# A change to a kernel

A Trainium2 kernel in raw Bass for eight cores. Each change is traced through the code before it is run; then its result is given, and at the end why.

## The inputs

From the reference program:

~~~python
kernel_name = 'mk_prb_d1_jaxref_1024_3d6b6d'
def setup_inputs(seed: int = 0):
    np.random.seed(seed)
    _w = jnp.asarray
    def _L0_attn_setup():
        import jax, jax.numpy as jnp
        import numpy as np
        D_K = 128
        key = jax.random.key(seed)
        ks = jax.random.split(key, 5)
        B, T, D = (4, 2048, 1024)
        scale = 0.02
        return {'x': jax.random.normal(ks[0], (B, T, D), dtype=jnp.float32), 'Wq': jax.random.normal(ks[1], (D, D_K), dtype=jnp.float32) * scale, 'Wk': jax.random.normal(ks[2], (D, D_K), dtype=jnp.float32) * scale, 'Wv': jax.random.normal(ks[3], (D, D_K), dtype=jnp.float32) * scale, 'Wo': jax.random.normal(ks[4], (D_K, D), dtype=jnp.float32) * scale}
    _L0_attn_in = _L0_attn_setup()
    def _L0_ffn_setup():
        import jax, jax.numpy as jnp
        import numpy as np
        B, S, D_MODEL, D_FF = (4, 2048, 1024, 4096)
        def _quantum_transform(hidden, theta, w_real, w_imag):
            imag = w_imag * jnp.sin(theta + hidden * 0.1)
            quantum_phase = jnp.cos(theta) * w_real + jnp.sin(theta) * w_imag
            return hidden + quantum_phase * imag * 0.1
        key = jax.random.key(seed)
        ks = jax.random.split(key, 8)
        return {'x': jax.random.normal(ks[0], (B, S, D_MODEL), dtype=jnp.float32), 'W1': jax.random.normal(ks[1], (D_MODEL, D_FF), dtype=jnp.float32) * (1.0 / np.sqrt(D_MODEL)), 'b1': jnp.zeros((D_FF,), dtype=jnp.float32), 'quantum_phases': jax.random.normal(ks[2], (D_FF,), dtype=jnp.float32) * (2.0 * np.pi), 'quantum_weights_real': jax.random.normal(ks[3], (D_FF,), dtype=jnp.float32) * 0.1, 'quantum_weights_imag': jax.random.normal(ks[4], (D_FF,), dtype=jnp.float32) * 0.1, 'W2': jax.random.normal(ks[5], (D_FF, D_MODEL), dtype=jnp.float32) * (1.0 / np.sqrt(D_FF)), 'b2': jnp.zeros((D_MODEL,), dtype=jnp.float32)}
    _L0_ffn_in = _L0_ffn_setup()
    _d = {
        "L0_attn_x": _L0_attn_in["x"],
        "L0_attn_Wq": _L0_attn_in["Wq"],
        "L0_attn_Wk": _L0_attn_in["Wk"],
        "L0_attn_Wv": _L0_attn_in["Wv"],
        "L0_attn_Wo": _L0_attn_in["Wo"],
        "L0_ffn_W1": _L0_ffn_in["W1"],
        "L0_ffn_b1": _L0_ffn_in["b1"],
        "L0_ffn_quantum_phases": _L0_ffn_in["quantum_phases"],
        "L0_ffn_quantum_weights_real": _L0_ffn_in["quantum_weights_real"],
        "L0_ffn_quantum_weights_imag": _L0_ffn_in["quantum_weights_imag"],
        "L0_ffn_W2": _L0_ffn_in["W2"],
        "L0_ffn_b2": _L0_ffn_in["b2"],
    }
    _x0 = _d["L0_attn_x"]
    _d["L0_attn_x"] = jax.random.normal(jax.random.fold_in(jax.random.key(seed), 1), (16, 2048, 1024), dtype=_x0.dtype)
    del _x0
    return _d
~~~

## The kernel

This version passes the check below. Parts that the changes do not touch are left out, as marked.

~~~python
import math
import numpy as np
import ml_dtypes
from contextlib import ExitStack
import concourse.bass as bass
import concourse.mybir as mybir
from concourse.bass_utils import run_bass_kernel_spmd
F32 = mybir.dt.float32
BF16 = mybir.dt.bfloat16
AF = mybir.ActivationFunctionType
ALU = mybir.AluOpType
AX = mybir.AxisListType
NCORE = 8
T = 2048
D = 1024
DK = 128
DFF = 4096
NSEQ = 2
NTOK = NSEQ * T
NCD = D // 128
NCF = DFF // 128
GT = 256
NG = NTOK // GT
GPS = T // GT
QSCALE = float(DK) ** -0.5
LNEPS = 1e-5
LAG = 5
NRB = 12
XBAR = 4
WARM = 140
VMASK = 6
RELU_ACT = 16
HEAD = 4
NWIDE = 8
PIECES = (1,) * 20 + (2,) * 6
G0 = 4
NSUP = (NG - G0) // 2
HALF = NCF // 2
S0 = G0 * NCF
NW = S0 + NSUP * NCF
SEND = S0 + 2 * NCF * NSUP
NRING = 5
STAGED_AT = 55
KEPT_AT = 104
PLAIN_AT = 86
NPIECE = len(PIECES)
FIRST = [sum(PIECES[:p]) for p in range(NPIECE)]
PIECE_OF = [p for p in range(NPIECE) for _ in range(PIECES[p])]
MAGIC = 1.5 * 2.0 ** 23
PI_HI = 3.140625
PI_LO = math.pi - PI_HI
UNITS = [(0, c) for c in range(HEAD)]
# ... lines 53 to 57 left out
NU = len(UNITS)
UNIT_OF = {gc: u for u, gc in enumerate(UNITS)}
LAST_UNIT = {g: UNIT_OF[g, NCF - 1] if g < G0 else S0 + NCF * ((g - G0) // 2 + 1) - 1
             for g in range(NG)}
PASSES = [(g, a, b) for a, b in ((0, 6), (6, 12), (12, 18), (18, 25), (25, 32))
          for g in range(2)]
PASSES += [(g, 0, NCF) for g in range(2, G0)]
TURNS = [(UNIT_OF[g, c], c == a, c == b - 1, b == NCF)
         for g, a, b in PASSES for c in range(a, b)]
QK_AT = {20: 0, 28: 1, 37: 2}
QK_AT.update({32 * (g - 1) + 3: g for g in range(XBAR - 1, NG)})
VV_AT = {slot + (1 if g < XBAR else 8): g for slot, g in QK_AT.items()}
LOGITS_AT, PROBS_T_AT, MOVE_AT, EXP_AT, PV_AT = {}, {}, {}, {}, {}
LOAD_AT, STATS_AT, NORM_AT, TRANS_AT, RES_LOAD_AT, B2_AT, WO_AT = {}, {}, {}, {}, {}, {}, {}
LAGS = {}
def n_keys(J):
    return (J % 16 + 1) * 128
def n_seg(J):
    return (J % 16) // 4 + 1
def seg_w(J, si):
    return min(n_keys(J) - si * 512, 512)
def usual_lag(slot):
    return 9 if slot < 62 else LAG
# ... lines 81 to 136 left out
TURNS_AT = second_turns()
PASS_START = [sum(b - a for _, a, b in PASSES[:p]) for p in range(11)]
WO_AFTER = {PASS_START[6] + 2: 0, PASS_START[7] + 2: 1}
# ... lines 140 to 154 left out
TURN_DONE, BANK_DONE, EVICTED = count_turns()
TURN_CALL = {n: ns[-1] for slot in TURNS_AT for ns in TURNS_AT[slot] for n in ns}
PASS_OF_TURN = [p for p, (g, a, b) in enumerate(PASSES) for _ in range(a, b)]
PASS_LAST = [sum(b - a for _, a, b in PASSES[:p + 1]) - 1 for p in range(len(PASSES))]
def ring_of_acts():
    free, buf, given = [(i, None) for i in range(NRB)], {}, {}
    for slot in range(NU + 4):
        done = {HEAD - 1: range(0, HEAD - 1)}.get(slot, range(slot - 1, slot))
        for u in done:
            if 0 <= u < NU and slot >= HEAD - 1:
                buf[u], given[u] = free.pop(0)
        for ns in TURNS_AT.get(slot, []):
            for n in ns:
                free.append((buf[TURNS[n][0]], ns[-1]))
    return buf, given
RB_OF, RB_GIVEN = ring_of_acts()
def on_act(u):
    return (4 <= u < RELU_ACT and u % 2 == 0) or u >= STAGED_AT + 1
ACT_RELUS = [u for u in range(NW) if on_act(u)]
DVE_RELUS = [u for u in range(NU) if not on_act(u)]
RELU_NO = {u: i + 1 for us in (ACT_RELUS, DVE_RELUS) for i, u in enumerate(us)}
# ... lines 176 to 193 left out
LN_BUF, RES_BUF = tiles_in_memory()
RES_X = {t: t for t in range(4)}
RES_X.update({t: RES_BUF[t][0] for t in RES_BUF})
def numbered(keys):
    return {key: i + 1 for i, key in enumerate(keys)}
LOGITS_NO = numbered(LOGITS_AT[s] for s in sorted(LOGITS_AT))
PROBS_T_NO = numbered(key for s in sorted(PROBS_T_AT) for key in PROBS_T_AT[s])
# ... lines 201 to 215 left out
LN_LAND, RES_LAND = count_loads()
def count_stores():
    n, at = [0] * 5, {}
    for tile in range(2 * G0):
        n[RES_X[tile]] += 1
        at[tile] = n[RES_X[tile]]
    return at, n
STORE_NO, STORES = count_stores()
# ... lines 224 to 226 left out
    def attention(slot):
        if slot in QK_AT:
            uses.append(("qk", QK_AT[slot]))
        if slot in VV_AT:
            uses.append(("vv", VV_AT[slot]))
        if slot in LOGITS_AT:
            uses.append(("logits",) + LOGITS_AT[slot])
        for key in PROBS_T_AT.get(slot, []):
            uses.append(("probs_t",) + key)
        if slot in PV_AT:
            uses.append(("pv", PV_AT[slot]))
# ... lines 238 to 245 left out
    before = {key: uses[n - 2] if n >= 2 else None for n, key in enumerate(uses)}
    return bank, before
A_BANK, A_BEFORE = banks_of_attention()
CHAINS = (3, 6, 4, 2, 5, 7, 1)
PIPE = {(s, m): (7 * s + j) % 2 for s in range(NSUP) for j, m in enumerate(CHAINS)}
OUT_OF = {3: ((0, 1, 1), (1, 1, 1)), 6: ((1, 1, 1),), 4: ((1, 0, 1), (0, 0, 1)),
          2: ((1, 0, 1), (1, 1, -1)), 5: ((0, 1, 1), (0, 0, -1)), 7: ((0, 0, 1),),
          1: ((1, 1, 1), (0, 0, 1))}
LAST_OF = {m: "o" if m in (6, 2, 5, 7) else HALF - 1 for m in CHAINS}
SUM_OF = {6: ("21", "11", -1), 2: ("21", "22", 1), 5: ("11", "12", 1), 7: ("12", "22", -1),
          1: ("11", "22", 1)}
LHS_OF = {3: "11", 4: "22", 6: "z6", 2: "21", 5: "z5", 7: "12", 1: "11"}
# ... lines 258 to 272 left out
def start_of(s, c):
    return S0 + 2 * (NCF * s + c)
def ready(s, m, c):
    if c == "o":
        return start_of(s, 0) + (45 if m in (6, 2) else 13)
    if m == 3:
        return start_of(s, c) + 6
    if m == 4:
        return start_of(s, HALF + c) + 6
    return start_of(s, (0 if m == 6 else HALF) + c // 2 * 2 + 1) + 8
LAST_OUT = {(1, 0): 2, (0, 1): 5, (1, 1): 1, (0, 0): 1}
def items_in_time():
# ... lines 285 to 288 left out
    def may_go(s, m, c, tiles):
        j = 7 * s + CHAINS.index(m)
        return ready(s, m, c) <= slot and (c != 0 or empty.get(j - 2, 0) <= slot)
    def chain_ends(s, m, tiles):
        to = slot
# ... lines 294 to 316 left out
ITEM_LIST = [(slot, item) for slot in sorted(ITEMS_AT) for item in ITEMS_AT[slot]]
ITEM_NO, ITEM_SLOT = {}, {}
for _n, (_slot, _item) in enumerate(ITEM_LIST):
    ITEM_NO[_item[:3]], ITEM_SLOT[_item[:3]] = _n + 1, _slot
TILE_NO = {item[:3] + (t,): (n + 1, slot) for n, (slot, item) in enumerate(ITEM_LIST)
           for t in item[3]}
FIRST_SLOT = {}
for _slot, _item in ITEM_LIST:
    FIRST_SLOT.setdefault(_item[:3], _slot)
LAST_SLOT = max(ITEMS_AT) + 8
SUMS_AT = {}
# ... lines 328 to 332 left out
SUM_NO = numbered(key for slot in sorted(SUMS_AT) for key in SUMS_AT[slot])
PLAIN_OUTS = len(EVICTED)
OUT_NO = {key: PLAIN_OUTS + n for key, n in
          numbered(key for slot in sorted(OUTS_AT) for key in OUTS_AT[slot]).items()}
OUTS_OF = {(s, t, r, h): sorted((k for k in OUT_NO if k[0] == s and k[2:5] == (t, r, h)),
                                key=OUT_NO.get)
           for s in range(NSUP) for t in range(2) for r in range(2) for h in range(2)}
QUARTERS = [(t, r, h) for r, h in ((0, 1), (1, 1), (1, 0), (0, 0)) for t in range(2)]
# ... lines 341 to 344 left out
LATE = (1,)
# ... lines 346 to 361 left out
RING_PLACE, RING_AT = blocks_of_weights()
TAIL_AT = {}
# ... lines 364 to 367 left out
BUILDS_AT = {}
# ... lines 369 to 373 left out
BUILD_NO = numbered(key for slot in sorted(BUILDS_AT) for key in BUILDS_AT[slot])
NBUILD = len(BUILD_NO)
NSTAGE = 5
STAGE_OF = [n % NSTAGE if n < 25 else (0, 1, 2, 4)[(n - 25) % 4] for n in range(2 * HALF)]
STAGE_USES = [STAGE_OF.count(i) for i in range(NSTAGE)]
STAGE_TURN = [STAGE_OF[:n].count(STAGE_OF[n]) for n in range(2 * HALF)]
# ... lines 380 to 413 left out
XN_COL = NCF * D
RB_AT = XN_COL + 3 * NCD * GT
STACK = RB_AT + NRB * GT + 512
GRANULE, GIVEN, MOST = granules()
R_X = (2, 5, 1, 4)
R_BEFORE = (5, None, 6, 7)
def build_nc():
    nc = bass.Bass("TRN2", target_bir_lowering=False)
    def dram(name, shape, dt=F32, kind="ExternalInput"):
        return nc.dram_tensor(name, shape, dt, kind=kind).ap()
# ... lines 424 to 434 left out
    with ExitStack() as ctx:
        def sbuf(name, shape, dt=F32):
            return ctx.enter_context(nc.sbuf_tensor(name, shape, dt))
        def psum(name, shape, dt=F32):
            return ctx.enter_context(nc.psum_tensor(name, shape, dt))
        def sem(name):
            return ctx.enter_context(nc.semaphore(name))
        W1_sb = sbuf("W1_sb", [128, NCD * DFF], BF16)
        stack = sbuf("stack", [128, STACK], BF16)
        W2_sb = stack[:, 0:NCF * D]
        Wqkv_sb = sbuf("Wqkv_sb", [128, 3 * NCD * DK], BF16)
        Wq_sb, Wk_sb, Wv_sb = (Wqkv_sb[:, i * NCD * DK:(i + 1) * NCD * DK]
# ... lines 447 to 454 left out
        X = [sbuf(f"X{i}", [128, D])[:] for i in range(5)]
# ... lines 456 to 461 left out
        Q_fm = sbuf("Q_fm", [128, GT], BF16)
        K_fm = sbuf("K_fm", [128, T], BF16)
        V_tm = sbuf("V_tm", [128, T], BF16)
        lg = sbuf("lg", [128, T])
        pr = sbuf("pr", [128, T], BF16)
        pT = sbuf("pT", [128, T], BF16)
        diag = sbuf("diag", [128, 128], BF16)
        o_fm = [sbuf(f"o_fm{i}", [128, GT], BF16)[:] for i in range(3)]
        rb = [stack[:, RB_AT + i * GT:RB_AT + (i + 1) * GT] for i in range(NRB)]
        ss2 = sbuf("ss2", [128, 2 * GT], BF16)
        ss = [ss2[:, i * GT:(i + 1) * GT] for i in range(2)]
        u22 = sbuf("u22", [128, 2 * GT])
        u2 = [u22[:, i * GT:(i + 1) * GT] for i in range(2)]
        ss_wide = [ss2[:], stack[:, SS_COL:SS_COL + 2 * GT]]
        u2_wide = [u22[:], stack[:, U2_COL:U2_COL + 4 * GT].bitcast(F32)]
        b2_sb = stack[:, B2_COL:B2_COL + 2 * D].bitcast(F32)
        WoS_sb = stack[:, WOS_COL:WOS_COL + 512]
        bn = [sbuf(f"bn{i}", [128, 12]) for i in range(2)]
        mv4 = sbuf("mv4", [128, 4])
        rs4 = sbuf("rs4", [128, 4])
        mv = [mv4[:, 2 * i:2 * i + 2] for i in range(2)]
        rs = [rs4[:, 2 * i:2 * i + 2] for i in range(2)]
        mx = sbuf("mx", [128, 8])
        sm4 = sbuf("sm4", [128, 4])
        sm = [sm4[:, 2 * i:2 * i + 2] for i in range(2)]
        psO = [psum(f"psO{i}", [128, 512]) for i in range(4)]
        psW = [psum(f"psW{i}", [128, 512]) for i in range(2)]
        psA = [psum(f"psA{i}", [128, 512]) for i in range(2)]
        s_ones = sem("s_ones")
        s_angle = sem("s_angle")
        s_trig = sem("s_trig")
        s_phase = sem("s_phase")
        s_first = sem("s_first")
        s_second = sem("s_second")
        s_tr = sem("s_tr")
        s_qk = sem("s_qk")
        s_vv = sem("s_vv")
        s_logits = sem("s_logits")
        s_prt = sem("s_prt")
        s_pv = sem("s_pv")
        s_wo = sem("s_wo")
        s_sin = sem("s_sin")
        s_relu_act = sem("s_relu_act")
        s_relu_dve = sem("s_relu_dve")
        s_k = sem("s_k")
        s_v = sem("s_v")
        s_exp = sem("s_exp")
        s_pt = sem("s_pt")
        s_o = sem("s_o")
        s_xn_act = sem("s_xn_act")
        s_xn_dve = sem("s_xn_dve")
        s_u = sem("s_u")
        s_stats = sem("s_stats")
        s_eps = sem("s_eps")
        s_pow = sem("s_pow")
        s_norm = sem("s_norm")
        s_seen = sem("s_seen")
        s_own = sem("s_own")
        s_max = sem("s_max")
        s_sum = sem("s_sum")
        s_diag = sem("s_diag")
        s_evict = sem("s_evict")
        s_item = sem("s_item")
        s_zsum = sem("s_zsum")
        s_build = sem("s_build")
        s_wos = sem("s_wos")
        l_stage = [sem(f"l_stage{i}") for i in range(NSTAGE)]
        l_kept = [sem(f"l_kept{q}") for q in range(4)]
        l_plain = [sem(f"l_plain{i}") for i in range(2)]
        l_ring = [sem(f"l_ring{i}") for i in range(NRING)]
        l_tail = {m: sem(f"l_tail{m}") for m in LATE}
        l_rx = [[sem(f"l_rx{r}{h}") for h in range(2)] for r in range(2)]
        l_b2sb = sem("l_b2sb")
        s_b2 = sem("s_b2")
        l_ro = [[sem(f"l_ro{r}{h}") for h in range(2)] for r in range(2)]
        l_const = sem("l_const")
        l_idn = sem("l_idn")
        l_mask = sem("l_mask")
        l_wqkv = sem("l_wqkv")
        l_wo = sem("l_wo")
        l_xt = sem("l_xt")
        l_pt = sem("l_pt")
        l_b2 = [sem(f"l_b2_{i}") for i in range(5)]
        l_w1 = [sem(f"l_w1_{i}") for i in range(NPIECE)]
        l_w2 = [sem(f"l_w2_{i}") for i in range(NPIECE)]
        l_x = [sem(f"l_x{i}") for i in range(5)]
        l_h = [sem(f"l_h{i}") for i in range(4)]
        l_o = [[sem(f"l_o{i}{h}") for h in range(2)] for i in range(5)]
        b1c = fp_sb[:, 0:NCF]
        thc = fp_sb[:, NCF:2 * NCF]
        wrc = fp_sb[:, 2 * NCF:3 * NCF]
        wic = fp_sb[:, 3 * NCF:4 * NCF]
        tmp = [lg[:, i * NCF:(i + 1) * NCF] for i in range(6)]
        first_bank = psW + psO + psA
        first_sines = [ss[0], ss[1]] + [
            lg[:, 256 + 128 * i:384 + 128 * i].bitcast(BF16) for i in range(NWIDE - 2)]
        def bank_of_unit(u):
            return first_bank[u] if u < NWIDE else psW[u % 2]
        def sines_of_unit(u):
            return first_sines[u] if u < NWIDE else ss[u % 2]
        def unit_before(u):
            return u - NWIDE if u < NWIDE + 2 else u - 2
        def w1_block(c, k):
            p = PIECE_OF[c]
            at = FIRST[p] * D + (k * PIECES[p] + c - FIRST[p]) * 128
            return W1_sb[:, at:at + 128]
        def tokens_of(g):
            if g < G0:
                return xn[g % 3]
            return (xn[1], xn[2], xn_e, xn[0])[(g - G0) % 4]
        def o_of(g):
            if g < G0:
                return o_fm[g % 2]
            return o_fm[2] if g % 2 else o_fm[(g - G0) // 2 % 2]
        def granule(s, key, b):
            at = GRANULE[s, key, b]
            return stack[:, at:at + 512]
        def granule_given(e, s, key, b):
            kind, what = GIVEN[s, key, b]
            if kind == "kept":
                e.wait_ge(l_kept[what // 4], 16 * 4)
            elif kind == "turn":
                left_w2(e, what)
            elif kind == "item":
                e.wait_ge(s_item, ITEM_NO[what])
            else:
                e.wait_ge(s_zsum, SUM_NO[what])
        def left_w2(e, c):
            e.wait_ge(s_second, TURN_DONE[TURN_CALL[NU - NCF + c]])
            e.wait_ge(s_build, NBUILD)
            e.wait_ge(l_plain[0], 16 * 4)
            e.wait_ge(l_plain[1], 16 * 4)
        def staged(n, count=1):
            i, at = STAGE_OF[n // 2], n % 2 * 512
            if i < 2:
                pair = lg[:, 1024 + 512 * i:1536 + 512 * i].bitcast(BF16)
            else:
                pair = (pT, K_fm, V_tm)[i - 2][:, 1024:2048]
            return pair[:, at:at + 512 * count]
        def stages_left(e, *places):
            for i in places:
                e.wait_ge(l_stage[i], 16 * STAGE_USES[i])
        def ws_block(m, q):
            at = (CHAINS.index(m) * 4 + q) * 128
            return ws[at:at + 128, :]
        def weights_of(s, m, c):
            if s == NSUP - 1 and m in LATE:
                at = LATE.index(m) * 8 * D + c * 512
                return W1_sb[:, at:at + 512]
            at = RING_COL + RING_PLACE[s, m, c // 4][0] * 2048 + c % 4 * 512
            return stack[:, at:at + 512]
        def tile_at(s, t, r):
            return 2 * (G0 + 2 * s + r) + t
        def xn_columns(tile):
            g, tt = divmod(tile, 2)
            return tokens_of(g).rearrange("p (k n) -> p k n", k=NCD)[
                :, :, tt * 128:(tt + 1) * 128]
        def normed(tile):
            return {1: pr[:, 0:D], 2: pr[:, D:2 * D],
                    3: lg[:, 1024:1536].bitcast(BF16)}.get(tile, xn_tm[:])
        def bank_emptied(key):
            kind = key[0]
            if kind == "tr":
                return (s_xn_act, key[1] + 1) if key[1] < 3 else (s_xn_dve, key[1] - 2)
            if kind == "unit":
                return s_u, key[1] + 1
            if kind == "qk":
                return s_k, key[1] + 1
            if kind == "vv":
                return s_v, key[1] + 1
            if kind == "logits":
                return s_seen, LOGITS_NO[key[1:]]
            if kind == "probs_t":
                return s_pt, PROBS_T_NO[key[1:]]
            return s_o, key[1] + 1
        def tensor(e):
            def idle_work(n):
                for _ in range(n):
                    e.matmul(psO[3][:, 0:128], diag[:], diag[:], start=True, stop=True,
                             skip_group_check=True)
            def take_bank(*key):
                if A_BEFORE[key] is not None:
                    e.wait_ge(*bank_emptied(A_BEFORE[key]))
                return psA[A_BANK[key]]
            def transpose_tokens(tile):
                e.wait_ge(s_norm, tile + 1)
                if tile == 0:
                    e.wait_ge(l_idn, 16)
                ps = take_bank("tr", tile)[:].bitcast(BF16)
                tm = normed(tile)
                for k in range(NCD):
                    mm = e.transpose(ps[:, k * 128:(k + 1) * 128],
                                     tm[:, k * 128:(k + 1) * 128], idn_sb[:])
                mm.then_inc(s_tr, 1)
            def wait_tokens(g):
                if g == 0:
                    e.wait_ge(s_xn_act, 2)
                elif g == 1:
                    e.wait_ge(s_xn_act, 3)
                    e.wait_ge(s_xn_dve, 1)
                elif g < XBAR:
                    e.wait_ge(s_xn_dve, 2 * g - 1)
                else:
                    e.wait_ge(l_xt, 16 * (2 * (g - XBAR) + 2))
            def first_wide(w):
                s, c = divmod(w - S0, NCF)
                if c == 0:
                    wait_tokens(G0 + 2 * s + 1)
                e.wait_ge(s_u, w - 1)
                for k in range(NCD):
                    mm = e.matmul(
                        psW[w % 2][:], w1_block(c, k), xs[s % 2][:, :, k, :],
                        start=(k == 0), stop=(k == NCD - 1), skip_group_check=True)
                mm.then_inc(s_first, 1)
            def product(s, m, c, tiles):
                if c == "o":
                    g = G0 + 2 * s + (m in (6, 2))
                    e.wait_ge(s_o, 2 * g + 2)
                    if m in (6, 7):
                        e.wait_ge(s_wos, 1)
                    lhs = o_of(g)
                    rhs = {6: WoS_sb, 7: WoS_sb, 2: Wo_sb[:, 0:512], 5: Wo_sb[:, 512:D]}[m]
                else:
                    if m == 3:
                        e.wait_ge(s_relu_act, RELU_NO[S0 + NCF * s + c])
                    elif m == 4:
                        e.wait_ge(s_relu_act, RELU_NO[S0 + NCF * s + HALF + c])
                    elif c % 2 == 0:
                        e.wait_ge(s_zsum, SUM_NO[s, m, c // 2])
                    if s == NSUP - 1 and m in LATE:
                        if c == 0:
                            e.wait_ge(l_tail[m], 16 * 4)
                    elif c % 4 == 0:
                        i, turn = RING_PLACE[s, m, c // 4]
                        e.wait_ge(l_ring[i], 16 * turn)
                    at = c % 2 * 256
                    lhs = granule(s, LHS_OF[m], c // 2)[:, at:at + 256]
                    rhs = weights_of(s, m, c)
                for t in tiles:
                    if c == 0:
                        bank_left(s, m, t)
# ... lines 703 to 705 left out
            def bank_left(s, m, t):
                j = 7 * s + CHAINS.index(m) - 2
                if j < 0:
                    e.wait_ge(s_evict, EVICTED[NU - 1, 2 * PIPE[s, m] + t])
                else:
                    last = CHAINS[j % 7]
                    e.wait_ge(s_evict, max(OUT_NO[k] for k in OUT_NO if k[:3] == (j // 7, last, t)))
            def first(u):
                g, c = UNITS[u]
                bank = bank_of_unit(u)
                if c == FIRST[PIECE_OF[c]] and (g == 0 or (g == 1 and UNIT_OF[0, c] > u)):
                    e.wait_ge(l_w1[PIECE_OF[c]], 16)
                if c == 0:
# ... lines 719 to 728 left out
            def queries_keys(g):
                wait_tokens(g)
                if g == 0:
                    e.wait_ge(l_wqkv, 16)
                ps = take_bank("qk", g)
                for col, w in ((0, Wq_sb), (GT, Wk_sb)):
                    for k in range(NCD):
                        mm = e.matmul(
                            ps[:, col:col + GT], w[:, k * DK:(k + 1) * DK],
                            tokens_of(g)[:, k * GT:(k + 1) * GT], start=(k == 0),
                            stop=(k == NCD - 1), skip_group_check=True)
                mm.then_inc(s_qk, 1)
            def values(g):
                ps = take_bank("vv", g)
                for tt in range(2):
                    for k in range(NCD):
                        mm = e.matmul(
                            ps[:, tt * 128:(tt + 1) * 128],
                            tokens_of(g)[:, k * GT + tt * 128:k * GT + (tt + 1) * 128],
                            Wv_sb[:, k * DK:(k + 1) * DK], start=(k == 0),
                            stop=(k == NCD - 1), skip_group_check=True)
                mm.then_inc(s_vv, 1)
# ... lines 751 to 767 left out
            def probs_t(J, si):
                w = seg_w(J, si)
                e.wait_ge(s_diag, J + 1)
                ps = take_bank("probs_t", J, si)
                for c in range(w // 128):
                    mm = e.matmul(
                        ps[:, c * 128:(c + 1) * 128],
                        pr[:, si * 512 + c * 128:si * 512 + (c + 1) * 128], diag[:],
                        start=True, stop=True, skip_group_check=True)
                mm.then_inc(s_prt, 1)
# ... lines 778 to 791 left out
            def attention(slot):
                if slot in QK_AT:
                    queries_keys(QK_AT[slot])
                if slot in VV_AT:
                    values(VV_AT[slot])
                if slot in LOGITS_AT:
                    logits(*LOGITS_AT[slot])
                for key in PROBS_T_AT.get(slot, []):
                    probs_t(*key)
                if slot in PV_AT:
                    weighted(PV_AT[slot])
            def attention_out(g):
                if g == 0:
                    e.wait_ge(l_wo, 16)
                e.wait_ge(s_o, 2 * g + 2)
                for i in range(4):
                    tt, h = divmod(i, 2)
                    mm = e.matmul(
                        psO[i][:], o_of(g)[:, tt * 128:(tt + 1) * 128],
                        Wo_sb[:, h * 512:(h + 1) * 512], start=False, stop=False,
                        skip_group_check=True)
                mm.then_inc(s_wo, 1)
            def second(ns):
# ... lines 815 to 821 left out
                for i in range(4):
# ... lines 823 to 827 left out
                    for u in us:
                        c = UNITS[u][1]
                        mm = e.matmul(
                            psO[i][:], rb[RB_OF[u]][:, tt * 128:(tt + 1) * 128],
                            W2_sb[:, c * D + h * 512:c * D + (h + 1) * 512],
                            start=begins and u == us[0], stop=ends and u == us[-1],
                            skip_group_check=True)
                    if ends or i == 3:
                        mm.then_inc(s_second, 1)
                if ns[-1] in WO_AFTER:
# ... lines 838 to 866 left out
        def vector(e):
# ... lines 868 to 882 left out
            def normalise(tile, buf):
                i = tile % 2
                e.wait_ge(s_pow, tile + 1)
                if 4 <= tile <= 2 * XBAR:
                    e.wait_ge(s_tr, 1 if tile == 4 else tile)
                elif tile > 2 * XBAR:
                    e.wait_ge(l_xt, 16 * (tile - 2 * XBAR))
                e.tensor_scalar(normed(tile), X[buf], mv[i][:, 0:1], rs[i][:, 1:2],
                                ALU.subtract, ALU.mult).then_inc(s_norm, 1)
            def copy_tokens(tile):
                e.wait_ge(s_tr, tile + 1)
                if tile >= 6:
                    e.wait_ge(s_first, LAST_UNIT[tile // 2 - 3] + 1)
                src = psA[A_BANK["tr", tile]][:].bitcast(BF16).rearrange(
                    "p (k n) -> p k n", k=NCD)
                e.tensor_copy(xn_columns(tile), src).then_inc(s_xn_dve, 1)
            def relu(u):
                c = UNITS[u][1]
                e.wait_ge(s_u, u + 1)
                if RB_GIVEN[u] is not None:
                    e.wait_ge(s_second, TURN_DONE[RB_GIVEN[u]])
                e.tensor_scalar(rb[RB_OF[u]], u2[u % 2], b1c[:, c:c + 1], 0.0,
                                ALU.add, ALU.max).then_inc(s_relu_dve, 1)
            def hidden(u):
                c = UNITS[u][1]
                e.wait_ge(s_sin, u + 1)
                if u >= 2:
                    if on_act(u - 2):
                        e.wait_ge(s_relu_act, RELU_NO[u - 2])
                    else:
                        e.wait_ge(s_relu_dve, RELU_NO[u - 2])
                e.scalar_tensor_tensor(
                    u2[u % 2], sines_of_unit(u), Rp_sb[:, c:c + 1],
                    bank_of_unit(u)[:, 0:GT], ALU.mult, ALU.add).then_inc(s_u, 1)
            def unit(u):
                if u >= 1 and not on_act(u - 1):
                    relu(u - 1)
                hidden(u)
            def hidden_wide(w):
                c = (w - S0) % NCF
                e.wait_ge(s_sin, w + 1)
                e.wait_ge(s_relu_act, RELU_NO[max(w - 2, S0 - 1)])
                if w == S0 + 1:
                    left_w2(e, U2_COL // D)
                e.scalar_tensor_tensor(
                    u2_wide[w % 2], ss_wide[w % 2], Rp_sb[:, c:c + 1], psW[w % 2][:],
                    ALU.mult, ALU.add).then_inc(s_u, 1)
            def build(m, c):
                block = lambda r, h: W2_sb[:, (HALF * r + c) * D + h * 512:
                                           (HALF * r + c) * D + (h + 1) * 512]
                n = BUILD_NO[m, c] - 1
# ... lines 934 to 949 left out
            def combine(s, m, b):
                x, y, sign = SUM_OF[m]
                e.wait_ge(s_relu_act, RELU_NO[S0 + NCF * s + (0 if m == 6 else HALF) + 2 * b + 1])
                if m in (6, 5):
                    granule_given(e, s, LHS_OF[m], b)
                else:
                    e.wait_ge(s_zsum, SUM_NO[s, {2: 6, 7: 5, 1: 5}[m], b])
                if m == 1:
                    e.wait_ge(s_item, ITEM_NO[s, 4, 2 * b + 1])
                e.tensor_tensor(granule(s, LHS_OF[m], b), granule(s, x, b), granule(s, y, b),
                                ALU.add if sign > 0 else ALU.subtract).then_inc(s_zsum, 1)
            def add_out(s, m, t, r, h, sign):
                key = (s, m, t, r, h, sign)
                mine = OUTS_OF[s, t, r, h]
                before = mine.index(key)
                e.wait_ge(s_item, TILE_NO[s, m, LAST_OF[m], t][0])
                if before:
                    e.wait_ge(s_evict, OUT_NO[mine[before - 1]])
                else:
                    e.wait_ge(s_b2, B2_QUARTER_NO[s, t, r, h])
                cols = X[R_X[2 * r + t]][:, h * 512:(h + 1) * 512]
                e.tensor_tensor(cols, cols, psO[2 * PIPE[s, m] + t][:],
                                ALU.add if sign > 0 else ALU.subtract).then_inc(s_evict, 1)
# ... lines 973 to 1015 left out
            def attention(slot):
                if slot == 22:
                    e.wait_ge(s_tr, 4)
                if slot in LOGITS_AT:
                    see_logits(*LOGITS_AT[slot])
                if slot in EXP_AT:
                    normalise_probs(EXP_AT[slot])
            def evict(ns):
                g = UNITS[TURNS[ns[0]][0]][0]
                for i in range(4):
                    tt, h = divmod(i, 2)
                    tile = 2 * g + tt
                    buf = RES_X[tile]
                    e.wait_ge(s_second, BANK_DONE[ns[-1], i])
                    if TURNS[ns[-1]][3]:
                        e.wait_ge(l_b2[buf], 16 * B2_NO[tile])
                    e.tensor_tensor(X[buf][:, h * 512:(h + 1) * 512], psO[i][:],
                                    X[buf][:, h * 512:(h + 1) * 512],
                                    ALU.add).then_inc(s_evict, 1)
# ... lines 1035 to 1084 left out
                if slot in TRANS_AT and TRANS_AT[slot] < 2 * XBAR:
                    copy_tokens(TRANS_AT[slot])
                if slot >= 64:
                    attention(slot)
                for key in BUILDS_AT.get(slot, []):
                    build(*key)
                if slot == S0 - 1:
                    left_w2(e, WOS_COL // D)
                    e.tensor_tensor(WoS_sb, Wo_sb[:, 0:512], Wo_sb[:, 512:D],
                                    ALU.add).then_inc(s_wos, 1)
                for ns in TURNS_AT.get(slot, []):
                    if TURNS[ns[-1]][2]:
                        evict(ns)
        def scalar(e):
            def copy_tokens(tile):
                e.wait_ge(s_tr, tile + 1)
                src = psA[A_BANK["tr", tile]][:].bitcast(BF16).rearrange(
                    "p (k n) -> p k n", k=NCD)
                e.copy(xn_columns(tile), src).then_inc(s_xn_act, 1)
            def sines(u):
                c = UNITS[u][1]
                e.wait_ge(s_first, u + 1)
                if u == 0:
                    e.wait_ge(s_phase, 5)
                if u >= NWIDE:
                    e.wait_ge(s_u, unit_before(u) + 1)
                e.activation(sines_of_unit(u), bank_of_unit(u)[:, 0:GT], AF.Sin, scale=0.1,
                             bias=ph_sb[:, c:c + 1]).then_inc(s_sin, 1)
            def relu(u):
                c = UNITS[u][1]
                e.wait_ge(s_u, u + 1)
                if RB_GIVEN[u] is not None:
                    e.wait_ge(s_second, TURN_DONE[RB_GIVEN[u]])
                e.activation(rb[RB_OF[u]], u2[u % 2], AF.Relu,
                             bias=b1c[:, c:c + 1]).then_inc(s_relu_act, 1)
            def sines_wide(w):
                c = (w - S0) % NCF
                e.wait_ge(s_first, w + 1)
                e.wait_ge(s_u, max(w - 1, S0))
                if w == S0 + 1:
                    left_w2(e, SS_COL // D)
                e.activation(ss_wide[w % 2], psW[w % 2][:], AF.Sin, scale=0.1,
                             bias=ph_sb[:, c:c + 1]).then_inc(s_sin, 1)
            def relu_wide(w):
                s, c = divmod(w - S0, NCF)
                lo, hi = ("11", "21") if c < HALF else ("12", "22")
                b, i = divmod(c % HALF, 2)
                if i == 0:
                    granule_given(e, s, lo, b)
                    granule_given(e, s, hi, b)
                e.wait_ge(s_u, w + 1)
                at = GRANULE[s, lo, b]
                apart = GRANULE[s, hi, b] - at
                row = granule(s, lo, b).ap[0]
                acts = bass.AP(stack, at + i * GT, [list(row), [apart, 2], [1, GT]])
                e.activation(acts, u2_wide[w % 2].rearrange("p (a n) -> p a n", a=2), AF.Relu,
                             bias=b1c[:, c:c + 1]).then_inc(s_relu_act, 1)
            def queries_keys(g):
                if g == G0:
                    stages_left(e, 3)
                ps = psA[A_BANK["qk", g]]
                pos = (g % GPS) * GT
                e.wait_ge(s_qk, g + 1)
                e.activation(Q_fm[:], ps[:, 0:GT], AF.Copy, scale=QSCALE)
                e.copy(K_fm[:, pos:pos + GT], ps[:, GT:2 * GT]).then_inc(s_k, 1)
            def values(g):
                if g == G0:
                    stages_left(e, 4)
                pos = (g % GPS) * GT
                e.wait_ge(s_vv, g + 1)
                e.copy(V_tm[:, pos:pos + GT],
                       psA[A_BANK["vv", g]][:, 0:GT]).then_inc(s_v, 1)
            def probs_t(J, si):
                w = seg_w(J, si)
                e.wait_ge(s_prt, PROBS_T_NO[J, si])
                e.copy(pT[:, si * 512:si * 512 + w],
                       psA[A_BANK["probs_t", J, si]][:, 0:w]).then_inc(s_pt, 1)
            def weighted(J):
                g, half = divmod(J, 2)
                e.wait_ge(s_pv, J + 1)
                if 2 <= g < G0 + 1:
                    e.wait_ge(s_wo, g - 1)
                elif g == G0 + 2:
                    e.wait_ge(s_wo, G0)
                elif g > G0 + 1:
                    back = 1 if g % 2 else 2
                    s = (g - G0) // 2 - back
                    for m in (6, 2) if g % 2 else (5, 7):
                        e.wait_ge(s_item, ITEM_NO[s, m, "o"])
                e.copy(o_of(g)[:, half * 128:(half + 1) * 128],
                       psA[A_BANK["pv", J]][:, 0:128]).then_inc(s_o, 1)
            def exponentials(J):
                n = n_keys(J)
                e.preload_act_table_set("exp_and_others")
                e.wait_ge(s_max, J + 1)
                if J == 0:
                    e.wait_ge(s_tr, 3)
                elif J <= 2 * (XBAR - 1):
                    e.wait_ge(s_prt, PROBS_T_NO[J - 1, n_seg(J - 1) - 1])
                else:
                    e.wait_ge(l_pt, 16 * (J - 2 * (XBAR - 1)))
                e.activation(pr[:, 0:n], lg[:, 0:n], AF.Exp, bias=mx[:, 5:6],
                             accum_out=sm[J % 2][:, 0:1]).then_inc(s_exp, 1)
                e.preload_act_table_set("trig_and_small")
            def attention(slot):
                past = slot if slot <= S0 else slot - 1
                if past in QK_AT:
                    queries_keys(QK_AT[past])
                if past in VV_AT:
                    values(VV_AT[past])
                for key in PROBS_T_AT.get(slot, []):
                    probs_t(*key)
                if past in PV_AT:
                    weighted(PV_AT[past])
                if slot in EXP_AT:
                    exponentials(EXP_AT[slot])
            def load_ring(block, n):
                s, m, q = block
                i, turn = RING_PLACE[block]
                if n is None:
                    e.wait_ge(l_kept[i // 2], 16 * 4)
                else:
                    e.wait_ge(s_item, n)
                if s == 0:
                    if m == 1:
                        e.wait_ge(l_kept[q], 16 * 4)
                    elif m in (2, 5):
                        e.wait_ge(l_plain[m == 5], 16 * 4)
                    else:
                        stages_left(e, *range(NSTAGE))
                at = RING_COL + i * 2048
                e.dma_start(stack[:, at:at + 2048], ws_block(m, q)).then_inc(l_ring[i], 16)
            e.dma_start(idn_sb[:], idn).then_inc(l_idn, 16)
            for tile in range(4):
                e.dma_start(X[tile][:, 512:D],
                            x_in[tile * 128:(tile + 1) * 128, 512:D]).then_inc(l_x[tile], 16)
            e.preload_act_table_set("trig_and_small")
            e.wait_ge(s_angle, 4)
            e.activation(tmp[2], tmp[1], AF.Sin)
            e.activation(tmp[3], tmp[1], AF.Sin, bias=fc_sb[:, 0:1]).then_inc(s_trig, 1)
            copy_tokens(0)
            copy_tokens(1)
            for slot in range(LAST_SLOT):
                if slot < NU:
                    sines(slot)
                elif S0 < slot <= SEND and slot % 2 == 0:
                    sines_wide((slot + S0) // 2 - 1)
                if slot == HEAD - 1:
                    copy_tokens(2)
                if HEAD <= slot <= NU and on_act(slot - 1):
                    relu(slot - 1)
                if S0 + 4 <= slot <= SEND + 2 and slot % 2 == 0:
                    relu_wide((slot + S0) // 2 - 2)
                attention(slot)
                for block, n in RING_AT.get(slot - 1, []):
                    load_ring(block, n)
        def gpsimd(e):
            def load_w1(*pieces):
                for p in pieces:
                    cols = NCD * PIECES[p] * 128
                    src = w1[FIRST[p] * 128 * D:FIRST[p] * 128 * D + 128 * cols].rearrange(
                        "(p c) -> p c", p=128)
                    e.dma_start(W1_sb[:, FIRST[p] * D:FIRST[p] * D + cols],
                                src).then_inc(l_w1[p], 16)
            def load_w2(*pieces):
                for p in pieces:
                    cols = PIECES[p] * D
                    src = w2[FIRST[p] * 128 * D:FIRST[p] * 128 * D + 128 * cols].rearrange(
                        "(p c) -> p c", p=128)
                    e.dma_start(W2_sb[:, FIRST[p] * D:FIRST[p] * D + cols],
                                src).then_inc(l_w2[p], 16)
            def power(tile):
                i = tile % 2
                e.wait_ge(s_eps, tile + 1)
                e.tensor_tensor(rs[i][:, 1:2], rs[i][:, 0:1], fc_sb[:, 1:2],
                                ALU.pow).then_inc(s_pow, 1)
            def add_b2(tile):
                buf = RES_X[tile]
                if tile >= 4:
                    e.wait_ge(l_x[buf], 16 * RES_LAND[tile])
                e.dma_start(X[buf], b2rep, accum_op=ALU.add).then_inc(l_b2[buf], 16)
            e.wait_ge(l_h[0], 16)
            e.wait_ge(l_x[0], 16)
            load_w1(0, 1, 2)
            e.wait_ge(l_const, 16)
            power(0)
            load_w1(3)
            power(1)
            load_w1(4, 5, 6)
            power(2)
            load_w2(0)
            power(3)
            load_w2(1)
            load_w1(7)
            load_w2(2, 3, 4, 5)
            load_w1(8, 9, 10, 11)
            e.dma_start(Wqkv_sb[:], wqkv).then_inc(l_wqkv, 16)
            load_w1(12)
            load_w2(6, 7)
            load_w1(13)
            load_w2(8, 9, 10, 11)
            load_w1(14, 15, 16, 17, 18)
            load_w2(12, 13)
            load_w1(19)
            load_w2(14, 15, 16, 17)
            load_w1(20)
            e.dma_start(Wo_sb[:], wo).then_inc(l_wo, 16)
            load_w1(21, 22)
            load_w2(18, 19, 20)
            load_w1(23)
            load_w2(21, 22)
            load_w1(24, 25)
            load_w2(23, 24, 25)
            for slot in range(LAST_SLOT):
                if slot in STATS_AT:
                    power(STATS_AT[slot])
                if slot in B2_AT:
                    add_b2(B2_AT[slot])
                for s, t, r, h in QUARTER_B2_AT.get(slot, []):
                    cols = X[R_X[2 * r + t]][:, h * 512:(h + 1) * 512]
                    e.wait_ge(l_b2sb, 16)
                    e.wait_ge(l_rx[r][h], 32 * (s + 1))
                    e.tensor_tensor(cols, cols, b2_sb[:, h * 512:(h + 1) * 512],
                                    ALU.add).then_inc(s_b2, 1)
                for ns in TURNS_AT.get(slot, []):
                    if ns[-1] in B2_AFTER:
                        g = B2_AFTER[ns[-1]]
                        for tt in range(2):
                            e.wait_ge(s_evict, EVICTED[PASS_LAST[6 + g], 2 * tt + 1])
                            add_b2(2 * g + tt)
        def sync(e):
            def load_x(tile, buf):
                e.dma_start(X[buf],
                            x_in[tile * 128:(tile + 1) * 128, :]).then_inc(l_x[buf], 16)
            def wait_emptied(buf, by):
                kind, tile = by
                if kind == "norm":
                    e.wait_ge(s_norm, tile + 1)
                else:
                    e.wait_ge(l_o[buf][0], 16 * STORE_NO[tile])
                    e.wait_ge(l_o[buf][1], 16 * STORE_NO[tile])
            def keep_plain(half, q):
                row = HALF * half + 4 * q
                for p in range(PIECE_OF[row], PIECE_OF[row + 3] + 1):
                    e.wait_ge(l_w2[p], 16)
                src = W2_sb[:, row * D:(row + 4) * D].rearrange("p (c n) -> p c n", c=4)[
                    :, :, half * 512:(half + 1) * 512]
                dst = ws_block(5 if half else 2, q).rearrange("p (c n) -> p c n", c=4)
                e.dma_start(dst, src).then_inc(l_plain[half], 16)
            def keep_built(m, c):
                if m != 1 and c % 2 == 0:
                    return
                n = BUILD_NO[m, c] - 1
                e.wait_ge(s_build, n + 1)
                dst = ws_block(m, c // 4)[:, c % 4 * 512:(c % 4 + 1) * 512]
                if m != 1:
                    dst = ws_block(m, c // 4)[:, (c - 1) % 4 * 512:(c % 4 + 1) * 512]
                    e.dma_start(dst, staged(n - 1, 2)).then_inc(l_stage[STAGE_OF[n // 2]], 16)
                else:
                    e.dma_start(dst, W2_sb[:, c * D:c * D + 512]).then_inc(l_kept[c // 4], 16)
            def move_tokens(tile):
                e.wait_ge(s_norm, tile + 1)
                if tile // 2 == G0 + 2:
                    left_w2(e, NCF - 1)
                else:
                    e.wait_ge(s_first, LAST_UNIT[tile // 2 - (3 if tile // 2 < G0 + 2 else 4)] + 1)
                e.dma_start_transpose(xn_columns(tile), xn_tm[:]).then_inc(l_xt, 16)
            def move_probs(J):
                n = n_keys(J)
                dst = pT[:, 0:n].rearrange("p (c q) -> p c q", q=128)
                e.wait_ge(s_diag, J + 1)
                e.wait_ge(s_pv, J)
                if J == 2 * G0:
                    stages_left(e, 2)
                e.dma_start_transpose(dst, pr[:, 0:n]).then_inc(l_pt, 16)
            def load_tail(m, q, j, c):
                e.wait_ge(s_first, S0 + NCF * (NSUP - 1) + c + 1)
                at = j * 8 * D + q * 2048
                e.dma_start(W1_sb[:, at:at + 2048], ws_block(m, q)).then_inc(l_tail[m], 16)
            def load_quarter(s, t, r, h):
                i = 2 * r + t
                if s > 0:
                    e.wait_ge(l_ro[r][h], 32 * s)
                elif R_BEFORE[i] is None:
                    left_w2(e, X5_COL // D)
                    left_w2(e, X5_COL // D + 1)
                else:
                    wait_emptied(R_X[i], ("stored", R_BEFORE[i]))
                tile = tile_at(s, t, r)
                e.dma_start(X[R_X[i]][:, h * 512:(h + 1) * 512],
                            x_in[tile * 128:(tile + 1) * 128, h * 512:(h + 1) * 512]).then_inc(
                                l_rx[r][h], 16)
            def store_quarter(s, t, r, h):
                i = 2 * r + t
                tile = tile_at(s, t, r)
                e.wait_ge(s_evict, OUT_NO[OUTS_OF[s, t, r, h][-1]])
                e.dma_start(out[tile * 128:(tile + 1) * 128, h * 512:(h + 1) * 512],
                            X[R_X[i]][:, h * 512:(h + 1) * 512]).then_inc(l_ro[r][h], 16)
            def store(ns):
                g = UNITS[TURNS[ns[0]][0]][0]
                for i in range(4):
                    tt, h = divmod(i, 2)
                    tile = 2 * g + tt
                    buf = RES_X[tile]
                    e.wait_ge(s_evict, EVICTED[ns[-1], i])
                    e.dma_start(out[tile * 128:(tile + 1) * 128, h * 512:(h + 1) * 512],
                                X[buf][:, h * 512:(h + 1) * 512]).then_inc(l_o[buf][h], 16)
            e.dma_start(fp_sb[:], fpar).then_inc(l_const, 16)
            for tile in range(4):
                e.dma_start(X[tile][:, 0:512],
                            x_in[tile * 128:(tile + 1) * 128, 0:512]).then_inc(l_h[tile], 16)
            e.dma_start(mask_sb[:], maskd).then_inc(l_mask, 16)
            for slot in range(LAST_SLOT):
                if slot == 16:
                    e.wait_ge(s_u, 15)
                    load_x(4, 4)
                if slot in LOAD_AT:
                    buf, by = LN_BUF[LOAD_AT[slot]]
                    wait_emptied(buf, by)
                    load_x(LOAD_AT[slot], buf)
                if slot in TRANS_AT and TRANS_AT[slot] >= 2 * XBAR:
                    move_tokens(TRANS_AT[slot])
                if slot in MOVE_AT:
                    move_probs(MOVE_AT[slot])
                if slot == S0 + 8:
                    left_w2(e, B2_COL // D)
                    left_w2(e, B2_COL // D + 1)
                    e.dma_start(b2_sb, b2rep).then_inc(l_b2sb, 16)
                if slot in RES_LOAD_AT:
                    buf, by = RES_BUF[RES_LOAD_AT[slot]]
                    wait_emptied(buf, by)
                    load_x(RES_LOAD_AT[slot], buf)
                for ns in TURNS_AT.get(slot, []):
                    if TURNS[ns[-1]][2] and TURNS[ns[-1]][3]:
                        store(ns)
                for key in BUILDS_AT.get(slot - 1, []):
                    keep_built(*key)
                if 0 <= slot - PLAIN_AT < 32 and (slot - PLAIN_AT) % 4 == 0:
                    half, q = divmod((slot - PLAIN_AT) // 4, 4)
                    keep_plain(half, q)
                for late in TAIL_AT.get(slot, []):
                    load_tail(*late)
                for key in STORE_OUT_AT.get(slot, []):
                    store_quarter(*key)
                for key in QUARTER_AT.get(slot, []):
                    load_quarter(*key)
            for r in range(2):
                for h in range(2):
                    e.wait_ge(l_ro[r][h], 32 * NSUP)
            for buf in range(5):
                for h in range(2):
                    e.wait_ge(l_o[buf][h], 16 * STORES[buf])
        with nc.Block() as block:
            @block.sync
            def _(e):
                sync(e)
            @block.gpsimd
            def _(e):
                gpsimd(e)
            @block.vector
            def _(e):
                vector(e)
            @block.scalar
            def _(e):
                scalar(e)
            @block.tensor
            def _(e):
                tensor(e)
    return nc
def kernel(L0_attn_x, L0_attn_Wq, L0_attn_Wk, L0_attn_Wv, L0_attn_Wo,
           L0_ffn_W1, L0_ffn_b1, L0_ffn_quantum_phases,
           L0_ffn_quantum_weights_real, L0_ffn_quantum_weights_imag,
           L0_ffn_W2, L0_ffn_b2):
    f32 = lambda a: np.ascontiguousarray(np.asarray(a, dtype=np.float32))
    x = f32(L0_attn_x)
    wq, wk, wv, wo = f32(L0_attn_Wq), f32(L0_attn_Wk), f32(L0_attn_Wv), f32(L0_attn_Wo)
    w1, w2 = f32(L0_ffn_W1), f32(L0_ffn_W2)
    b2 = f32(L0_ffn_b2)
    def by_piece(w, axes):
        return np.concatenate([np.ascontiguousarray(
            w(slice(128 * FIRST[p], 128 * (FIRST[p] + PIECES[p]))).transpose(axes)
        ).reshape(-1) for p in range(NPIECE)])
# ... lines 1467 to 1495 left out
~~~

## The check

Each version is built for the chip and then run in the instruction-level simulator with its race detector on. The run must end, and the outputs must be finite and agree with the reference within bounds. A version can fail by a data race, a semaphore race, a deadlock, NaN or inf, wrong values, a read of memory that it has not written, or a refusal by the build. The simulator fills memory that was never written with NaN and refuses most reads of bytes that still belong to an earlier tile.

## Change 1, to the kernel above

~~~diff
--- before.py
+++ after.py
@@ -579,7 +579,7 @@
         def granule_given(e, s, key, b):
             kind, what = GIVEN[s, key, b]
             if kind == "kept":
-                e.wait_ge(l_kept[what // 4], 16 * 4)
+                e.wait_ge(l_kept[what // 4], 16)
             elif kind == "turn":
                 left_w2(e, what)
             elif kind == "item":
@@ -1202,12 +1202,12 @@
                 s, m, q = block
                 i, turn = RING_PLACE[block]
                 if n is None:
-                    e.wait_ge(l_kept[i // 2], 16 * 4)
+                    e.wait_ge(l_kept[i // 2], 16)
                 else:
                     e.wait_ge(s_item, n)
                 if s == 0:
                     if m == 1:
-                        e.wait_ge(l_kept[q], 16 * 4)
+                        e.wait_ge(l_kept[q], 16)
                     elif m in (2, 5):
                         e.wait_ge(l_plain[m == 5], 16 * 4)
                     else:
@@ -1332,16 +1332,18 @@
                 dst = ws_block(5 if half else 2, q).rearrange("p (c n) -> p c n", c=4)
                 e.dma_start(dst, src).then_inc(l_plain[half], 16)
             def keep_built(m, c):
-                if m != 1 and c % 2 == 0:
+                if (m != 1 and c % 2 == 0) or (m == 1 and c % 4 < 3):
                     return
                 n = BUILD_NO[m, c] - 1
                 e.wait_ge(s_build, n + 1)
-                dst = ws_block(m, c // 4)[:, c % 4 * 512:(c % 4 + 1) * 512]
                 if m != 1:
                     dst = ws_block(m, c // 4)[:, (c - 1) % 4 * 512:(c % 4 + 1) * 512]
                     e.dma_start(dst, staged(n - 1, 2)).then_inc(l_stage[STAGE_OF[n // 2]], 16)
                 else:
-                    e.dma_start(dst, W2_sb[:, c * D:c * D + 512]).then_inc(l_kept[c // 4], 16)
+                    src = W2_sb[:, (c - 3) * D:(c + 1) * D].rearrange("p (c n) -> p c n", c=4)[
+                        :, :, 0:512]
+                    dst = ws_block(m, c // 4).rearrange("p (c n) -> p c n", c=4)
+                    e.dma_start(dst, src).then_inc(l_kept[c // 4], 16)
             def move_tokens(tile):
                 e.wait_ge(s_norm, tile + 1)
                 if tile // 2 == G0 + 2:
~~~

### Trace

1. The hunks, in order.
- `granule_given`: the "kept" branch now waits for `l_kept[what // 4]` at 16 where it was 64.
- `load_ring`: the branch for `n is None` waits for `l_kept[i // 2]` at 16. The branch for `s == 0`, `m == 1` waits for `l_kept[q]` at 16.
- `keep_built`: for `m == 1` it returns unless `c % 4 == 3`. The common `dst = ...` line goes. The `m == 1` branch now sends one DMA from four W2 rows, columns 0:512, to the whole of `ws_block(1, c // 4)`, with one increment of `l_kept[c // 4]`.
- Touched: `W2_sb` (a slice of `stack`), DRAM `ws`, and the four semaphores `l_kept0..3`. No allocation changes.

2. Semaphore totals. `l_kept = [sem(f"l_kept{q}") for q in range(4)]`. `left_w2` and `build` show that a half has HALF = 16 rows, so c runs 0..15.
- First trips: c = 0, 1, 2 have c % 4 = 0, 1, 2 and return. c = 3 issues and adds 16 to `l_kept[0]`.
- Middle: c = 7 adds 16 to `l_kept[1]`, c = 11 to `l_kept[2]`.
- Last: c = 15 adds 16 to `l_kept[3]`.

Each semaphore ends at exactly 16, and all three printed waits ask for exactly 16. The Trainium skill's DMA page says only the full increment means that all the data has landed, and warns against two DMAs in flight sharing a semaphore. Here each semaphore has a single DMA, so no other increment can fill the count.

3. Is a wait at 64 left anywhere? The printed uses of `l_kept` are `granule_given` and two in `load_ring`, all changed. `stages_left` uses `l_stage`, `left_w2` uses `l_plain`, and the 64 left in `load_ring` is on `l_plain[m == 5]`, which still gets four DMAs per half from `keep_plain`. The wait `l_tail[m], 16 * 4` still matches the four loads `load_tail` names by q. Parts of `build`, `product` and the vector loop are left out, so a use there cannot be excluded by eye, and none is assumed.

4. Shapes and indices of the new DMA. For c = 3: `W2_sb[:, 0:4096]`, rearranged with c=4 to [128, 4, 1024], then `[:, :, 0:512]` gives [128, 4, 512]. For c = 15: columns 12·1024 = 12288 to 16384, rows 12..15. W2 has NCF·D = 32768 columns, so this is in bounds. `ws_block(1, q)` is 128 rows of 2048 columns, as `load_ring` copies it into `stack[:, at:at + 2048]`. Rearranged with c=4 it is [128, 4, 512], matching the source.

Placement: old row c went to columns `c % 4 * 512`. New row (c-3)+j goes to j·512, and since c-3 is a multiple of 4, j equals that row's remainder. The bytes are at the same place, so `weights_of` with `c % 4 * 512` reads what it read before.

5. Is the access pattern legal? Partitions are dim 0, 128 of them. The later dims step 1024 and 1 inside one partition's row, so nothing steps a partition in a later dim. Both sides are BF16, so the HWDGE queue of sync needs no cast. With 128 partitions over 16 engines each engine moves 8 × 4 runs of 1 KiB, which is 32 descriptors a side and far below the 65,535 limit.

6. Are all four rows built when the DMA goes? It waits for `s_build` at `BUILD_NO[m, c]` of the fourth row only. Vector increments `s_build` in its own order, numbered by `numbered(key for slot in sorted(BUILDS_AT) ...)`. So the question is whether (1, c-3), (1, c-2) and (1, c-1) carry smaller numbers.

The filling of `BUILDS_AT` is left out. What is printed: staged builds use n directly in `STAGE_OF`, which has 2·HALF = 32 pair entries, so they need n below 64. They send at odd c from `staged(n - 1, 2)` into `(c - 1) % 4 * 512`, so even c comes immediately before odd c there. An ascending c for `m == 1` is the plain reading, though the deciding line is unseen. With ascending c, the number for c = 3 implies c = 0, 1, 2, and the wait covers all four rows.

7. Could a removed intermediate `s_build` wait have protected something else on sync? Later sync work that needs builds names its own waits: `move_tokens` for `tile // 2 == G0 + 2`, `load_quarter` for R_BEFORE None and the `b2_sb` load call `left_w2`, which waits for `s_build` at NBUILD. Staged sends wait for their own n. Nothing printed leans on the dropped waits for c % 4 < 3.

8. Can a row be overwritten before its now later read? Row 0, columns 0:512, used to be read right after its build; now it is read with row 3. The next writers of the rows that these sends read are granules and ring blocks. A "kept" granule waits for `l_kept[what // 4]`, the group holding that row. Ring place i spans 2048 columns, two rows, and waits for `l_kept[i // 2]`, two places per group of four rows. The old 64 also demanded all four transfers, so these writers were already held until the last one.

A "turn" goes through `left_w2`, which does not wait for `l_kept`, but its granules lie outside those rows. The new pattern skips columns 512:1024 (512 of every 1024), as the four old sends did.

9. Does DRAM `ws_block(1, q)` have its data before it is read? For s = 0, `load_ring` waits for `l_kept[q]` at 16 on the scalar queue. Later ring loads follow that wait in scalar's program order. `load_tail` for m = 1 on sync waits for `s_first` of a unit in the last super-group. The tensor engine reaches that after products of earlier super-groups, which waited for `l_ring` loads issued behind `l_kept`. The chain keeps its links with the new value.

10. Deadlock? Each group's DMA is issued in the `keep_built` call of its c = 3, 7, 11 or 15, the same call that issued the group's last old DMA when c ascends. The full count arrives no later in program order, and sync has fewer waits in front of it. No new cycle follows.

11. The deleted `dst` line: for `m != 1` it was overwritten on the next line, and the new `m == 1` branch sets its own `dst`. No name is read unset.

12. Weighing: no fault follows from the printed lines. The riskiest new access is the four-row read of W2, closed by `e.wait_ge(s_build, n + 1)` on the fourth row provided builds of m = 1 ascend, and on the reuse side by `e.wait_ge(l_kept[what // 4], 16)`. The forecast is that the version passes, the residue being the unseen build order and unseen uses of `l_kept`.

Verdict before the run: it passes the check (chance of passing: 93 in 100).

### Result

The version passed the check. It also gave the right result on a Trainium2 chip.

## Why change 1 passed

A near version deadlocked:

~~~text
DeadlockException: Deadlock detected!
simulate(): machine quiescent with 5 timeline(s) still parked — deadlock:
  Core 0: ACT is stuck at I-5163 (EventSemaphore, just before kernel.py:1140): l_kept2 (Sem145) is 16 and must be >= 64. Everything found on this core that adds to it has run; SP I-230 (DMACopy, kernel.py:1346) is the last in program order.
  Core 0: PL is stuck at I-760 (EventSemaphore, just before kernel.py:1259): s_eps (Sem125) is 13 and must be >= 14. DVE I-2116 (TensorScalarPtr, kernel.py:881) would add 1, but comes 49 instructions after I-2067, where DVE is stuck; 18 more instructions would add to it.
[cut]
~~~

From that version to this one:

~~~diff
--- before.py
+++ after.py
@@ -580,5 +580,5 @@
             kind, what = GIVEN[s, key, b]
             if kind == "kept":
-                e.wait_ge(l_kept[what // 4], 16 * 4)
+                e.wait_ge(l_kept[what // 4], 16)
             elif kind == "turn":
                 left_w2(e, what)
~~~

The change cuts the sends of a kept group from four DMAs to one. `keep_built` returns for `m == 1` unless `c % 4 == 3`, so c = 3, 7, 11 and 15 each add 16 once to `l_kept[c // 4]`, and every semaphore ends at 16. A wait left at 64 could never be met. All three printed waits were lowered together, two in `load_ring` and one in `granule_given`, so they still mean that the group has landed.

The near version differs in one line, `e.wait_ge(l_kept[what // 4], 16 * 4)` in `granule_given`. Its message fits that line: ACT is stuck because `l_kept2` "is 16 and must be >= 64", and everything found that adds to it has run. The caller is `relu_wide`, the only printed caller of `granule_given` in `scalar`: counted back from the hunk at line 1202, line 1140 is its `e.activation(acts, ...)`. The Pool wait on `s_eps` is downstream: the DVE instruction that would add to it comes after the place where DVE is stuck.

The single DMA is sound if `e.wait_ge(s_build, n + 1)` for the fourth row also covers the three earlier rows. That order is left out; the pass supports it. The source takes columns 0:512 of four rows, as the four old sends did, and writers held on `l_kept` still wait for the whole group. The deciding rule, count against increments, comes from the code and the message; the Trainium skill adds that only a full 16 means all data has landed.

The trace in hindsight. Steps 2 and 3 decided it: one increment of 16 per group, and every printed wait on `l_kept` lowered to match. The near run confirms that a single wait left at 64 hangs.

Step 2 has one false source: "`left_w2` and `build` show that a half has HALF = 16 rows". `left_w2` names no `HALF`; the value is `HALF = NCF // 2` with NCF = 4096 // 128 = 32. The 16 stands.

Step 6 rested on the left-out filling of `BUILDS_AT`, step 8 on the left-out `granules` and `RING_COL`, and step 9 on the left-out order of items and ring loads. For this program the pass settles the doubts over build order and over an unseen wait at 64 that is reached; on the chip the right result is one observation.

To carry over. When several DMAs that count on one semaphore are merged into one, recount its final value and check every wait on it in every engine and helper, then check that the one remaining producer wait covers all the rows the merged DMA reads.
